# A change to a kernel

A Trainium2 kernel in Tile. Each change is traced through the code before it is run; then its result is given, and at the end why.

## The inputs

From the reference program:

~~~python
kernel_name = 'mk_seq_preln_d1_jaxref_r8_61decb'
_drawn_inputs = setup_inputs
def setup_inputs(seed: int=0):
    np.random.seed(seed)
    _w = jnp.asarray
    def _L0_attn_setup():
        import jax, jax.numpy as jnp
        import numpy as np
        import math
        NH, NKV, D = (32, 8, 128)
        def _alibi_slopes(n):
            cp2 = 2 ** math.floor(math.log2(n))
            base = 2.0 ** (-8.0 / cp2)
            slopes = base ** np.arange(1, cp2 + 1, dtype=np.float32)
            if cp2 != n:
                extra_base = 2.0 ** (-4.0 / cp2)
                extra = extra_base ** np.arange(1, 1 + 2 * (n - cp2), 2, dtype=np.float32)
                slopes = np.concatenate([slopes, extra])
            return slopes.astype(np.float32)
        key = jax.random.key(seed)
        k1, k2, k3 = jax.random.split(key, 3)
        B, S, H = (4, 128, 512)
        qkv_out = NH * D + 2 * NKV * D
        return {'hidden_states': jax.random.normal(k1, (B, S, H), jnp.float32) * 0.02, 'w_qkv': jax.random.normal(k2, (H, qkv_out), jnp.float32) * 0.02, 'w_o': jax.random.normal(k3, (NH * D, H), jnp.float32) * 0.02}
    _L0_attn_in = _L0_attn_setup()
    def _L0_ffn_setup():
        import jax, jax.numpy as jnp
        import numpy as np
        IN_F = 512
        OUT_F = 512
        N_CLUSTERS = 64
        THRESHOLD = 0.01
        TEMPERATURE = 0.1
        BATCH, SEQ = (4, 256)
        key = jax.random.key(seed)
        k1, k2, k3, k4, k5 = jax.random.split(key, 5)
        s = 1.0 / np.sqrt(IN_F)
        return {'input': jax.random.normal(k1, (BATCH, SEQ, IN_F), dtype=jnp.float32), 'weight': jax.random.normal(k2, (OUT_F, IN_F), dtype=jnp.float32) * s, 'bias': jax.random.uniform(k3, (OUT_F,), dtype=jnp.float32, minval=-s, maxval=s), 'centroids': jax.random.normal(k4, (N_CLUSTERS, IN_F), dtype=jnp.float32) * s, 'assignments': jax.random.randint(k5, (OUT_F,), 0, N_CLUSTERS, dtype=jnp.int32)}
    _L0_ffn_in = _L0_ffn_setup()
    _d = {'L0_attn_hidden_states': _L0_attn_in['hidden_states'], 'L0_attn_w_qkv': _L0_attn_in['w_qkv'], 'L0_attn_w_o': _L0_attn_in['w_o'], 'L0_ffn_weight': _L0_ffn_in['weight'], 'L0_ffn_bias': _L0_ffn_in['bias'], 'L0_ffn_centroids': _L0_ffn_in['centroids'], 'L0_ffn_assignments': _L0_ffn_in['assignments']}
    _x0 = _d['L0_attn_hidden_states']
    _d['L0_attn_hidden_states'] = jax.random.normal(jax.random.fold_in(jax.random.key(seed), 1), (8, 256, 512), dtype=_x0.dtype)
    del _x0
    return _d
def setup_inputs(seed=0):
    import zlib
    import numpy as np
    out = dict(_drawn_inputs(seed))
    spreads = {}
    factors = {'L0_ffn_bias': 3.354}
    for name, (base, spread) in spreads.items():
        noise = np.random.default_rng([zlib.crc32(name.encode()), seed]).standard_normal(out[name].shape)
        drawn = base * np.exp(spread * noise) if base else spread * noise
        out[name] = jnp.asarray(drawn.astype(out[name].dtype))
    for name, factor in factors.items():
        out[name] = (out[name] * factor).astype(out[name].dtype)
    return out
~~~

## The kernel

This version passes the check below.

~~~python
import math
from contextlib import ExitStack
import numpy as np
import concourse.bass as bass
import concourse.bacc as bacc
import concourse.tile as tile
from concourse import mybir
from concourse.bass import ts
from concourse.bass_utils import run_bass_kernel_spmd
from concourse.masks import make_identity
from concourse._compat import with_exitstack
F32 = mybir.dt.float32
I32 = mybir.dt.int32
AF = mybir.ActivationFunctionType
ALU = mybir.AluOpType
AX = mybir.AxisListType
PSUM = bass.MemoryType.PSUM
B, S, H = 8, 256, 512
NH, NKV, D = 32, 8, 128
G = NH // NKV
NCL = 64
P = 128
NC_H = H // P
PT_TOK = 2 * S
NPAIR = B // 2
TPP = PT_TOK // P
NT = B * S // P
EPS = 1e-5
THRESHOLD = 0.01
TEMPERATURE = 0.1
MASKED = 3.0e38
X2_BUFS = 8
def alibi_slopes(n):
    base = 2.0 ** (-8.0 / n)
    return [float(s) for s in base ** np.arange(1, n + 1, dtype=np.float32)]
def sqrt_distances():
    k = np.arange(P)[:, None]
    q = np.arange(S)[None, :]
    d = np.where(q >= k, np.sqrt(np.maximum(q - k, 0).astype(np.float32)), np.float32(MASKED))
    return np.ascontiguousarray(d.astype(np.float32))
@with_exitstack
def block_kernel(
    ctx: ExitStack,
    tc: tile.TileContext,
    x: bass.AP,
    w_qkv: bass.AP,
    w_o: bass.AP,
    w_ffn_t: bass.AP,
    ffn_bias: bass.AP,
    centroids_t: bass.AP,
    assignments: bass.AP,
    dist: bass.AP,
    out: bass.AP,
):
    nc = tc.nc
    xf = x.flatten_outer_dims()
    of = out.flatten_outer_dims()
    slopes = alibi_slopes(NH)
    ctx.enter_context(tc.manual_schedule())
    const = ctx.enter_context(tc.tile_pool(name="const", bufs=1))
    wpool = ctx.enter_context(tc.tile_pool(name="w", bufs=1))
    work = ctx.enter_context(tc.tile_pool(name="work", bufs=1))
    small = ctx.enter_context(tc.tile_pool(name="small", bufs=4))
    dram = ctx.enter_context(tc.tile_pool(name="dram", bufs=4, space=bass.MemoryType.DRAM))
    p_acc = ctx.enter_context(tc.tile_pool(name="p_acc", bufs=3, space=PSUM))
    p_long = ctx.enter_context(tc.tile_pool(name="p_long", bufs=1, space=PSUM))
    p_sc = ctx.enter_context(tc.tile_pool(name="p_sc", bufs=2, space=PSUM))
    p_tp = ctx.enter_context(tc.tile_pool(name="p_tp", bufs=1, space=PSUM))
    x2_hbm = [dram.tile([PT_TOK, H], F32, tag=f"x2_hbm{p}", name=f"x2_hbm{p}", bufs=1) for p in range(NPAIR - 2)]
    y_hbm = [dram.tile([PT_TOK, H], F32, tag=f"y_hbm{p}", name=f"y_hbm{p}", bufs=1) for p in range(NPAIR - 2)]
    alibi_hbm = [dram.tile([P, G * S], F32, tag=f"al_hbm{kv}", name=f"al_hbm{kv}", bufs=1) for kv in range(NKV)]
    sub = ALU.subtract
    gp, ve = nc.gpsimd.tensor_tensor, nc.vector.tensor_tensor
    def a_side(raw, s1, s2, s4):
        return dict(A11=raw[0], A12=raw[1], A21=raw[2], A22=raw[3], S1=s1, S2=s2, S3=raw[2], S4=s4)
    def b_side(raw, t1, t2, t4):
        return dict(B11=raw[0], B12=raw[1], B21=raw[2], B22=raw[3], T1=t1, T2=t2, T3=raw[1], T4=t4)
    def a_sums(tt, a, which="S1 S2 S3 S4"):
        for s in which.split():
            if callable(a[s]):
                a[s] = a[s]()
            if s == "S1":
                tt(a["S1"], a["A21"], a["A22"], ALU.add)
            elif s == "S2":
                tt(a["S2"], a["S1"], a["A11"], sub)
            elif s == "S3":
                tt(a["S3"], a["A11"], a["A21"], sub)
            else:
                tt(a["S4"], a["A12"], a["S2"], sub)
    def b_sums(tt, b, which="T1 T2 T3 T4"):
        for s in which.split():
            if callable(b[s]):
                b[s] = b[s]()
            if s == "T1":
                tt(b["T1"], b["B12"], b["B11"], sub)
            elif s == "T2":
                tt(b["T2"], b["B22"], b["T1"], sub)
            elif s == "T3":
                tt(b["T3"], b["B22"], b["B12"], sub)
            else:
                tt(b["T4"], b["B21"], b["T2"], sub)
    FACTORS = {1: ("A11", "B11"), 2: ("A12", "B21"), 3: ("S4", "B22"), 4: ("A22", "T4"),
               5: ("S1", "T1"), 6: ("S2", "T2"), 7: ("S3", "T3")}
    def strassen(name, tag, a, b, pairs, c, n):
        ps = {}
        def product(i, bank, first):
            mms = pairs(a[FACTORS[i][0]], b[FACTORS[i][1]])
            for j, (cols, lhsT, rhs) in enumerate(mms):
                nc.tensor.matmul(bank[:, cols], lhsT=lhsT, rhs=rhs, start=first and j == 0,
                                 stop=j == len(mms) - 1, skip_group_check=True)
        def like(bank, x):
            return bank[:, :n] if len(x.shape) == 2 else bank[:, :n].rearrange("p (e t) -> p e t", e=x.shape[1])
        def step(i):
            if i in (1, 5):
                pool, t = (p_long, tag) if i == 1 else (p_acc, "acc")
                ps[i] = pool.tile([P, 512], F32, tag=t, name=f"ps_{name}{'ac'[i == 5]}")
            if i in (1, 6, 7, 4):
                product(i, ps[1], i == 1)
                x = c[{1: 0, 6: 1, 7: 3, 4: 2}[i]]
                nc.scalar.copy(x, like(ps[1], x))
            elif i == 2:
                bank = p_acc.tile([P, 512], F32, tag="acc", name=f"ps_{name}b")
                product(2, bank, True)
                nc.vector.tensor_add(c[0], c[0], like(bank, c[0]))
            elif i == 5:
                product(5, ps[5], True)
                nc.vector.tensor_add(c[3], c[3], like(ps[5], c[3]))
            else:
                product(3, ps[5], False)
                nc.vector.tensor_add(c[1], c[1], like(ps[5], c[1]))
        return step
    x2 = {}
    def load_x2(t):
        x2[t] = work.tile([P, H], F32, tag="x2", name=f"x2_{t}", bufs=X2_BUFS)
        nc.sync.dma_start(x2[t], xf[ts(t, P), :])
    xn_sb = {}
    wv, wk, wq, wo = {}, {}, {}, {}
    HH = H // 2
    def load_wv(p, half, behind=None):
        w = wpool.tile([P, NC_H, 512], F32, tag="wv", name="wv")
        if behind is not None:
            nc.gpsimd.tensor_copy(w[:, 0, :1], behind[:, 0, :1])
        nc.sync.dma_start(
            w, w_qkv[:, (NH + NKV) * D + half * 512 : (NH + NKV) * D + (half + 1) * 512]
            .rearrange("(c p) n -> p c n", p=P))
        wv[p, half] = [w[:, 2 * k : 2 * k + 2, ts(m, HH)] for m in range(2) for k in range(2)]
    def load_w_ffn():
        w = wpool.tile([P, NC_H, H + NCL], F32, tag="wv", name="w_ffn")
        nc.sync.dma_start(w[:, :, :H], w_ffn_t.rearrange("(c p) n -> p c n", p=P))
        nc.sync.dma_start(w[:, :, H:], centroids_t.rearrange("(c p) n -> p c n", p=P))
        return w
    def load_wk(p, j):
        w = wpool.tile([P, NC_H, 2 * D], F32, tag="wk", name="wk")
        nc.sync.dma_start(
            w, w_qkv[:, (NH + 2 * j) * D : (NH + 2 * j + 2) * D].rearrange("(c p) n -> p c n", p=P))
        wk[p, j] = [w[:, 2 * k : 2 * k + 2, ts(m, D)] for m in range(2) for k in range(2)]
    def sum_weights(tt, blocks, at, n, which="S1 S2 S3 S4"):
        s = wpool.tile([P, 3, 2, n], F32, tag="e_t", name="e_t")
        blocks[at] = a_side(blocks[at], *(s[:, j] for j in range(3)))
        a_sums(tt, blocks[at], which)
    def load_wq(g):
        kv = g % NKV
        w = wpool.tile([P, NC_H, G * D], F32, tag="wq", name="wq", bufs=2)
        nc.sync.dma_start(
            w, w_qkv[:, kv * G * D : (kv + 1) * G * D].rearrange("(c p) n -> p c n", p=P))
        v = w.rearrange("p (k c) (e m d) -> p k c e m d", k=2, e=2, m=2)
        s = [lambda n=n, b=b: wpool.tile([P, 2, 2, D], F32, tag=f"wq_{n}", name=f"wq_{n}", bufs=b)
             for n, b in (("s1", 2), ("s2", 1), ("s4", 1))]
        wq[g] = a_side([v[:, k, :, :, m, :] for m in range(2) for k in range(2)], *s)
    def load_wo(g):
        kv = g % NKV
        w = wpool.tile([P, 2, 2, 2, HH], F32, tag="wo", name="wo", bufs=2)
        nc.sync.dma_start(
            w.rearrange("p e k n c -> p (e k) (n c)"),
            w_o[kv * G * D : (kv + 1) * G * D, :].rearrange("(h p) n -> p h n", p=P))
        t = [lambda n=n, b=b: wpool.tile([P, 2, HH], F32, tag=f"wo_{n}", name=f"wo_{n}", bufs=b)
             for n, b in (("t1", 2), ("t2", 1), ("t4", 1))]
        wo[g] = b_side([w[:, :, k, n, :] for k in range(2) for n in range(2)], *t)
    for i in range(TPP):
        load_x2(i)
    load_wk(0, 0)
    load_wq(0)
    eps = const.tile([P, 1], F32, name="eps")
    nc.gpsimd.memset(eps, EPS)
    ones = const.tile([P, P], F32, name="ones")
    nc.gpsimd.memset(ones, 1.0)
    ident = const.tile([P, P], F32, name="ident")
    make_identity(nc, ident)
    dist_sb = const.tile([P, S], F32, name="dist_sb")
    nc.gpsimd.dma_start(dist_sb, dist)
    hits_any = const.tile([P, NCL], F32, name="hits_any")
    nc.vector.memset(hits_any, 0.0)
    bias_bc = const.tile([P, H], F32, name="bias_bc")
    def norm_stats(*tiles):
        n = len(tiles)
        mv = small.tile([P, 2, 2], F32, tag="mv", name="mv", bufs=2)[:, :n]
        for j, t in enumerate(tiles):
            stats = small.tile([P, 6], F32, tag="stats", name=f"stats_{t}")
            nc.vector.bn_stats(stats, x2[t])
            nc.vector.bn_aggr(mv[:, j], stats)
        return mv, tiles
    def norm_root(found):
        mv, tiles = found
        rstd = small.tile([P, 2], F32, tag="rstd", name="rstd", bufs=2)[:, : len(tiles)]
        nc.scalar.activation(rstd, mv[:, :, 1], AF.Sqrt, bias=eps)
        return mv, tiles, rstd
    def norm_scale(found):
        mv, tiles, rstd = found
        nc.vector.reciprocal(rstd, rstd)
        shift = small.tile([P, 2], F32, tag="shift", name="shift", bufs=2)[:, : len(tiles)]
        nc.vector.scalar_tensor_tensor(shift, mv[:, :, 0], -1.0, rstd, ALU.mult, ALU.mult)
        return tiles, rstd, shift
    def norm_write(found, tags=("xn", "xn")):
        tiles, rstd, shift = found
        for j, t in enumerate(tiles):
            xn = xn_sb[t] = work.tile([P, H], F32, tag=tags[j], name=f"xn_{t}", bufs=2)
            nc.scalar.activation(xn, x2[t], AF.Identity, bias=shift[:, j : j + 1], scale=rstd[:, j : j + 1])
    def normalise(found, tags=("xn", "xn")):
        norm_write(norm_scale(norm_root(found)), tags)
    def transpose_into(dst, xn, t, tp=None, copy=nc.scalar.copy):
        if tp is None:
            tp = p_tp.tile([P, 512], F32, tag="tp", name=f"tpx_{t}")
        for c in range(NC_H):
            nc.tensor.transpose(tp[:, ts(c, P)], xn[:, ts(c, P)], ident)
        copy(dst, tp.rearrange("p (c q) -> p c q", c=NC_H))
    xT = {}
    xB = {}
    def norm_tile(p, i, **kw):
        if i == 0:
            xT[p] = work.tile([P, NC_H, PT_TOK], F32, tag="xT", name="xT", bufs=2)
        t = p * TPP + i
        transpose_into(xT[p][:, :, ts(i, P)], xn_sb[t], t, **kw)
    def sum_x(p, which):
        if p in xB:
            b_sums(ve, xB[p], which)
            return
        s = work.tile([P, 3, 2, S], F32, tag="xT_t", name="xT_t")
        xB[p] = b_side([xT[p][:, 2 * k : 2 * k + 2, ts(n, S)] for k in range(2) for n in range(2)],
                       *(s[:, j] for j in range(3)))
        b_sums(ve, xB[p], which)
    kT_sb, qT_sb, v_sb = {}, {}, {}
    def project_v(p, half, i):
        if i == 0:
            v_sb[p, half] = work.tile([P, TPP, 512], F32, tag="v", name="v", bufs=2)
        v = v_sb[p, half]
        return strassen("v", "aw", wv[p, half], xB[p],
                        lambda w, x: [(slice(0, HH), x[:, c, ts(i, P)], w[:, c, :]) for c in range(2)],
                        [v[:, n * 2 + i, ts(m, HH)] for m in range(2) for n in range(2)], HH)
    def project_k(p, j):
        kT = kT_sb[p, j] = work.tile([P, 2, PT_TOK], F32, tag="kT", name="kT", bufs=2)
        return strassen("k", "aw", wk[p, j], xB[p],
                        lambda w, x: [(slice(0, S), w[:, c, :], x[:, c, :]) for c in range(2)],
                        [kT[:, m, ts(n, S)] for m in range(2) for n in range(2)], S)
    def project_q(g):
        qT = qT_sb[g] = work.tile([P, G, PT_TOK], F32, tag="qT", name="qT", bufs=2)
        v = qT.rearrange("p (e m) t -> p e m t", m=2)
        return strassen("q", "aq", wq[g], xB[g // NKV],
                        lambda w, x: [(ts(e, S), w[:, c, e, :], x[:, c, :]) for e in range(2) for c in range(2)],
                        [v[:, :, m, ts(n, S)] for m in range(2) for n in range(2)], 512)
    bias_sb = {}
    def alibi_bias(g):
        p, kv = divmod(g, NKV)
        t = bias_sb[g] = work.tile([P, G, S], F32, tag="alibi", name="alibi", bufs=2)
        if p == 0:
            for h in range(G):
                nc.gpsimd.tensor_scalar(t[:, h, :], dist_sb, -slopes[kv * G + h], None, ALU.mult)
            nc.sync.dma_start(alibi_hbm[kv], t.rearrange("p h q -> p (h q)"))
        else:
            nc.sync.dma_start(t.rearrange("p h q -> p (h q)"), alibi_hbm[kv])
    K0, K1 = G * S, G * P
    J0, J1 = K0 // 32, K1 // 32
    s_sb, inv_sb, bc_sb = {}, {}, {}
    def scores(u, i):
        g, bb = divmod(u, 2)
        qT, kT = qT_sb[g], kT_sb[g // NKV, g % NKV // 2][:, g % 2, :]
        t0 = bb * S
        bias = bias_sb[g]
        if i == 0:
            s_sb[u] = work.tile([P, K0 + K1], F32, tag="s", name="s", bufs=3)
        s = s_sb[u]
        sc = p_sc.tile([P, 512], F32, tag="sc", name="sc")
        if i < 2:
            hh = 2 * i
            nc.tensor.matmul(sc, lhsT=kT[:, t0 : t0 + P], rhs=qT[:, hh : hh + 2, t0 : t0 + S],
                             start=True, stop=True)
            nc.vector.scalar_tensor_tensor(
                s[:, hh * S : (hh + 2) * S], sc, D ** -0.5,
                bias[:, hh : hh + 2, :].rearrange("p h q -> p (h q)"), ALU.mult, ALU.add)
        else:
            nc.tensor.matmul(sc, lhsT=kT[:, t0 + P : t0 + S], rhs=qT[:, :, t0 + P : t0 + S],
                             start=True, stop=True)
            nc.vector.scalar_tensor_tensor(
                s[:, K0:].rearrange("p (h q) -> p h q", h=G), sc.rearrange("p (h q) -> p h q", h=G),
                D ** -0.5, bias[:, :, :P], ALU.mult, ALU.add)
    def over_keys(s, r, which, op):
        a, b = which * J0, 2 * J0 + which * J1
        first, second = r[:, a : a + J0], r[:, b : b + J1]
        nc.vector.tensor_reduce(first, s[:, :K0].rearrange("p (j q) -> p j q", q=32), AX.X, op, apply_transpose=True)
        nc.vector.tensor_reduce(second, s[:, K0:].rearrange("p (j q) -> p j q", q=32), AX.X, op, apply_transpose=True)
        late = first.rearrange("p (h i) -> p h i", h=G)[:, :, 4:8]
        nc.vector.tensor_tensor(late, late, second.rearrange("p (h i) -> p h i", h=G), op)
    def over_quadrants(u, r, has_max, has_sum):
        lo, hi = (0 if has_max else J0), (2 * J0 if has_sum else J0)
        tp = p_tp.tile([P, 512], F32, tag="tp", name="tp_r")
        nc.tensor.transpose(tp[:hi, :P], r[:, :hi], ident)
        row = small.tile([2 * J0, 32], F32, tag="row", name="row", bufs=2)
        for on, a, op in ((has_max, 0, ALU.max), (has_sum, J0, ALU.add)):
            if on:
                nc.vector.tensor_reduce(row[a : a + J0], tp[a : a + J0, :P].rearrange("j (c q) -> j q c", q=32),
                                        AX.X, op)
        if has_sum:
            nc.vector.reciprocal(row[J0:], row[J0:])
        hbm = dram.tile([2 * J0, 32], F32, tag="row_hbm", name="row_hbm")
        nc.sync.dma_start(hbm[lo:hi], row[lo:hi])
        for on, i in ((has_max, 0), (has_sum, 1)):
            if on:
                if i == 0 or u == 0:
                    bc_sb[u] = work.tile([P, 2, G, S], F32, tag="bc", name="bc")
                to = bc_sb[min(u, NU - 1)][:, i if u < NU else 0]
                if i == 1:
                    inv_sb[u - 1] = to
                nc.sync.dma_start(to.rearrange("p h q -> p (h q)"),
                                  hbm[ts(i, J0)].rearrange("j q -> (j q)").partition_broadcast(P))
    def subtract_max(u, i):
        s, mx = s_sb[u], bc_sb[u][:, 0]
        if i == 0:
            k0 = s[:, :K0].rearrange("p (h q) -> p h q", h=G)
            gp(k0, k0, mx, sub)
        else:
            k1 = s[:, K0:].rearrange("p (h q) -> p h q", h=G)
            ve(k1, k1, mx[:, :, P:], sub)
    o_sb = {}
    def attend(u, e):
        g, bb = divmod(u, 2)
        p, kv = divmod(g, NKV)
        v = v_sb[p, kv // 4]
        vc = ts(kv % 4, D)
        i0 = bb * 2
        pT, inv = s_sb[u], inv_sb[u]
        if e == 0:
            oT = work.tile([P, 2, 2, 2, P], F32, tag="oT", name="oT")
            o_s = work.tile([P, 3, 2, P], F32, tag="o_s", name="o_s")
            o_sb[u] = oT, a_side([oT[:, :, k, m, :] for m in range(2) for k in range(2)],
                                 *(o_s[:, j] for j in range(3)))
        oT = o_sb[u][0]
        hh = 2 * e
        av = p_acc.tile([P, 512], F32, tag="acc", name="av")
        av3 = av.rearrange("p (h q) -> p h q", h=2)
        nc.tensor.matmul(av, lhsT=v[:, i0, vc], rhs=pT[:, hh * S : (hh + 2) * S], start=True, stop=False)
        nc.tensor.matmul(av3[:, :, P:S], lhsT=v[:, i0 + 1, vc],
                         rhs=pT[:, K0 + hh * P : K0 + (hh + 2) * P].rearrange("p (h q) -> p h q", h=2),
                         start=False, stop=True)
        ve(oT[:, e].rearrange("p k m q -> p k (m q)"), av3, inv[:, hh : hh + 2, :], ALU.mult)
    late_adds = []
    def project_out(u):
        direct = u == NU - 1
        g, bb = divmod(u, 2)
        a, b = o_sb[u][1], wo[g]
        t = g // NKV * TPP + bb * 2
        c11, c12, c21, c22 = (x2[t + m][:, ts(n, HH)] for m in range(2) for n in range(2))
        snap = None if direct else work.tile([P, 3, HH], F32, tag="snap", name="snap")
        ps = {}
        def product(i, bank, first):
            x, y = a[FACTORS[i][0]], b[FACTORS[i][1]]
            for e in range(2):
                nc.tensor.matmul(bank[:, :HH], lhsT=x[:, e, :], rhs=y[:, e, :], start=first and e == 0,
                                 stop=e == 1, skip_group_check=True)
        def step(i):
            if i in (1, 6, 7, 4):
                if i == 1:
                    ps[1] = p_long.tile([P, 512], F32, tag="aw", name="ps_oa")
                product(i, ps[1], i == 1)
                if i == 4:
                    nc.vector.tensor_add(c21, c21, ps[1][:, :HH])
                else:
                    j, c = {1: (0, c11), 6: (1, c12), 7: (2, c22)}[i]
                    if direct:
                        nc.vector.tensor_add(c, c, ps[1][:, :HH])
                        return
                    nc.scalar.copy(snap[:, j], ps[1][:, :HH])
                    late_adds.append((c, snap[:, j]))
            elif i == 2:
                bank = p_acc.tile([P, 512], F32, tag="acc", name="ps_ob")
                product(2, bank, True)
                nc.vector.tensor_add(c11, c11, bank[:, :HH])
            else:
                if i == 5:
                    ps[5] = p_acc.tile([P, 512], F32, tag="acc", name="ps_oc")
                product(i, ps[5], i == 5)
                c = c22 if i == 5 else c12
                nc.vector.tensor_add(c, c, ps[5][:, :HH])
        return step
    def flush_adds():
        for c, s in late_adds:
            gp(c, c, s, ALU.add)
        late_adds.clear()
    y_sb, xnT_sb, stores = {}, {}, []
    def ffn_transpose(t, tag="xnT", **kw):
        xnT_sb[t] = work.tile([P, NC_H, P], F32, tag=tag, name=f"xnT_{tag}")
        transpose_into(xnT_sb[t], xn_sb[t], t, **kw)
    ffn_sb = {}
    SPLIT = (1, 2, 3)
    def ffn_product(t, w, at, n, bank, chunks=range(NC_H)):
        for c in chunks:
            nc.tensor.matmul(bank[:, :n], lhsT=xnT_sb[t][:, c, :], rhs=w[:, c, at : at + n],
                             start=c == 0, stop=c == NC_H - 1)
    def ffn_logits_product(t, w_ffn, pool=p_sc, tag="sc"):
        lg = pool.tile([P, 512], F32, tag=tag, name="lg")
        ffn_product(t, w_ffn, H, NCL, lg)
        ffn_sb[t] = lg[:, :NCL]
    def ffn_dense(t, w_ffn, chunks=range(NC_H), pool=p_acc, tag="acc"):
        if 0 in chunks:
            y_sb[t] = [pool.tile([P, 512], F32, tag=tag, name="ps_f")]
        ffn_product(t, w_ffn, 0, H, y_sb[t][0], chunks)
    def ffn_second(t, w_ffn):
        second = p_sc.tile([P, 512], F32, tag="sc", name="ps_lg")
        ffn_product(t, w_ffn, HH, HH + NCL, second)
        ffn_sb[t] = second[:, HH : HH + NCL]
        y_sb[t] = [None, second[:, :HH]]
    def ffn_first(t, w_ffn):
        first = p_acc.tile([P, 512], F32, tag="acc", name="ps_f")
        ffn_product(t, w_ffn, 0, HH, first)
        y_sb[t][0] = first[:, :HH]
    def ffn_max(t):
        lg = ffn_sb[t]
        nmax = small.tile([P, 1], F32, tag="cmax", name="cmax")
        nc.vector.tensor_reduce(nmax, lg, AX.X, ALU.max, negate=True)
        nc.vector.tensor_scalar(nmax, nmax, 1.0 / TEMPERATURE, None, ALU.mult)
        ffn_sb[t] = lg, nmax
    def ffn_exp(t, e=None):
        lg, nmax = ffn_sb[t]
        if e is None:
            e = small.tile([P, NCL], F32, tag="e", name="e", bufs=3)
        esum = small.tile([P, 1], F32, tag="esum", name="esum")
        nc.scalar.activation(e, lg, AF.Exp, bias=nmax, scale=1.0 / TEMPERATURE, accum_out=esum)
        ffn_sb[t] = e, esum
    def ffn_bias_add(t, y=None):
        if y is None:
            y = work.tile([P, H], F32, tag="y", name="y", bufs=2)
        n = H // len(y_sb[t])
        for h, ps in enumerate(y_sb[t]):
            nc.vector.tensor_add(y[:, ts(h, n)], ps, bias_bc[:, ts(h, n)])
        y_sb[t] = y
    def ffn_hits(t):
        e, esum = ffn_sb[t]
        nc.vector.reciprocal(esum, esum)
        nc.vector.tensor_scalar(e, e, esum, THRESHOLD, ALU.mult, ALU.is_gt)
        nc.vector.tensor_tensor(hits_any, hits_any, e, ALU.max)
    def ffn_qsel(t):
        qsel = small.tile([P, 1], F32, tag="qsel", name="qsel")
        nc.vector.tensor_reduce(qsel, ffn_sb[t][0], AX.X, ALU.max)
        ffn_sb[t] = qsel
    def ffn_end(t):
        p, i = divmod(t, TPP)
        y, qsel = y_sb[t], ffn_sb[t]
        if t in SPLIT:
            nc.vector.tensor_scalar(y, y, qsel, None, ALU.mult)
        else:
            nc.vector.scalar_tensor_tensor(y, y, qsel, x2[t], ALU.mult, ALU.add)
        if p < NPAIR - 2:
            stores.append((y_hbm[p][ts(i, P), :], y))
            stores.append((x2_hbm[p][ts(i, P), :], x2[t]))
    NG = NPAIR * NKV
    NU = 2 * NG
    SPP = 2 * NKV
    onehot = const.tile([NCL, H], F32, name="onehot")
    def load_assignments():
        asg = work.tile([NCL, H], I32, tag="y", name="asg", bufs=2)
        nc.sync.dma_start(asg, assignments.partition_broadcast(NCL))
        return asg
    def onehot_of_columns(asg):
        wrap = work.tile([NCL, H], F32, tag="y", name="wrap", bufs=2)
        nc.vector.tensor_copy(onehot, asg)
        nc.vector.tensor_scalar(wrap, onehot, 0.0, float(NCL), ALU.is_lt, ALU.mult)
        nc.vector.tensor_add(onehot, onehot, wrap)
        nc.vector.tensor_scalar(onehot, onehot, 0.0, float(NCL - 1), ALU.max, ALU.min)
        cid_i = const.tile([NCL, 1], I32, name="cid_i")
        nc.gpsimd.iota(cid_i, pattern=[[0, 1]], base=0, channel_multiplier=1)
        cid = const.tile([NCL, 1], F32, name="cid")
        nc.vector.tensor_copy(cid, cid_i)
        nc.vector.tensor_scalar(onehot, onehot, cid, None, ALU.is_equal)
    warm = small.tile([P, 1], F32, tag="qsel", name="warm")
    nc.scalar.activation(warm, eps, AF.Sqrt)
    tp1 = p_sc.tile([P, 512], F32, tag="sc", name="tpx_1")
    tp2 = p_sc.tile([P, 512], F32, tag="sc", name="tpx_2")
    for i in range(14):
        nc.tensor.matmul(tp1[:, :P], lhsT=ones, rhs=ones, start=True, stop=True)
    found01 = norm_stats(0, 1)
    normalise(found01)
    found23 = norm_stats(2, 3)
    norm_tile(0, 0)
    sum_x(0, "")
    found23 = norm_root(found23)
    norm_tile(0, 1, tp=tp1, copy=nc.vector.tensor_copy)
    norm_write(norm_scale(found23), tags=("y", "y"))
    alibi_bias(0)
    sum_weights(gp, wk, (0, 0), D, "S1")
    load_wv(0, 0, wk[0, 0]["S1"])
    a_sums(gp, wk[0, 0], "S2 S3 S4")
    a_sums(gp, wq[0], "S1 S2")
    load_wq(1)
    load_wo(0)
    nc.sync.dma_start(bias_bc, ffn_bias.partition_broadcast(P))
    k, q = project_k(0, 0), project_q(0)
    k(1)
    norm_tile(0, 2, tp=tp2, copy=nc.vector.tensor_copy)
    norm_tile(0, 3)
    k(2)
    sum_x(0, "T1 T2 T3 T4")
    a_sums(gp, wq[0], "S3 S4")
    q(1), q(2), k(6), k(7), k(5), k(4), k(3)
    sum_weights(ve, wv, (0, 0), HH)
    q(6), q(7), q(5), q(4), q(3)
    a_sums(gp, wq[1], "S1 S2 S3")
    w_ffn = None
    y_late = None
    back = []
    last = NT - TPP
    first_late = last - TPP
    found = None
    for u in range(NU + 2):
        g, bb = divmod(u, 2)
        p, kv = divmod(g, NKV)
        slot = u % SPP
        own, old, out_ = u < NU, 0 < u <= NU, u >= 2
        more_q, more_p = own and g + 1 < NG, own and p + 1 < NPAIR
        r = small.tile([P, 2 * (J0 + J1)], F32, tag="r", name="r", bufs=2) if own or old else None
        nothing = lambda i: None
        if own:
            scores(u, 0)
            scores(u, 1)
        flush_adds()
        if bb == 0 and g >= 1:
            b_sums(gp, wo[g - 1], "T2 T4")
        if 0 < u < NU:
            subtract_max(u - 1, 0)
        e, qq = nothing, nothing
        if own and slot in (0, 1, 8, 9):
            e = project_v(p, slot // 8, bb)
        elif own and slot in (3, 7, 11):
            e = project_k(p, (slot + 1) // 4)
        elif more_p and slot == 15:
            e = project_k(p + 1, 0)
        if more_q:
            if bb == 0:
                q = project_q(g + 1)
            qq = q
        ww = {}
        def w(*steps):
            for i in steps:
                if out_:
                    if i == 1:
                        ww[0] = project_out(u - 2)
                    ww[0](i)
        t_ffn = None
        if own and 3 <= slot < 7 and 0 < p < NPAIR - 1:
            t_ffn = (p - 1) * TPP + slot - 3
        if u >= NU - 2:
            t_ffn = first_late + u - (NU - 2)
        def f(part):
            if t_ffn is not None:
                if part == 0:
                    ffn_transpose(t_ffn)
                elif part == 1:
                    ffn_second(t_ffn, w_ffn)
                elif part == 1.5:
                    ffn_first(t_ffn, w_ffn)
                    ffn_max(t_ffn)
                    ffn_exp(t_ffn)
                elif part == 2:
                    ffn_bias_add(t_ffn, y_late[:, t_ffn % TPP, :] if t_ffn >= first_late else None)
                else:
                    ffn_hits(t_ffn)
                    ffn_qsel(t_ffn)
                    ffn_end(t_ffn)
        t_norm = None
        if more_p and slot in (10, 11):
            t_norm = (p + 1) * TPP + 2 * (slot - 10)
        elif own and p > 0 and slot in (2, 4) and p < NPAIR - 1:
            t_norm = (p - 1) * TPP + slot - 2
        elif u in (NU - 3, NU - 1):
            t_norm = (NPAIR - 2) * TPP + u - (NU - 3)
            if u == NU - 3:
                found_late = norm_stats(t_norm + 2, t_norm + 3)
        def norm(part):
            nonlocal found
            if t_norm is not None:
                found = (lambda _: norm_stats(t_norm, t_norm + 1), norm_root, norm_scale, norm_write)[part](found)
        def max_and_old():
            scores(u, 2)
            over_keys(s_sb[u], r, 0, ALU.max)
            if old:
                subtract_max(u - 1, 1)
            if u > 0 and slot in (0, 8):
                a_sums(ve, wv[p, slot // 8], "S3 S4")
        def more_sums():
            if more_p and slot == 14:
                sum_x(p + 1, "T3 T4")
        def exp_old():
            if old:
                nc.scalar.activation(s_sb[u - 1], s_sb[u - 1], AF.Exp)
        def sum_old():
            if old:
                over_keys(s_sb[u - 1], r, 1, ALU.add)
        alone = u == 0 or NU - 2 <= u < NU
        def rows_max():
            if alone:
                over_quadrants(u, r, True, False)
        def rows():
            if old:
                over_quadrants(u, r, own and not alone, True)
        def behind_rows():
            f(3)
            norm(2)
            if own and (slot == 7 or slot == 15 and more_p):
                sum_weights(ve, wv, (p, 1) if slot == 7 else (p + 1, 0), HH, "S1 S2")
            if more_p and slot == 13:
                sum_x(p + 1, "T1 T2")
        def av(i):
            if out_:
                attend(u - 2, i)
                if i == 1:
                    a_sums(gp, o_sb[u - 2][1])
        def x(i):
            if more_p and slot in (11, 12):
                norm_tile(p + 1, 2 * (slot - 11) + i)
        if bb == 0 and own:
            qq(1), e(1), max_and_old(), e(2), f(0), av(0), e(6), exp_old(), av(1), more_sums(), f(1), rows_max(), f(1.5), e(7), qq(2)
            if u == 4:
                onehot_of_columns(asg)
            f(2), norm(0), e(5), e(4), qq(6), e(3), x(0), w(1), x(1), sum_old(), w(5, 6), norm(1), qq(7), w(2)
            rows(), behind_rows(), w(7, 3), norm(3), w(4)
        elif u < NU - 1:
            e(1), qq(4), e(2), max_and_old(), f(0), e(6), av(0), exp_old(), e(7), av(1), f(1), f(1.5), e(5), qq(5)
            f(2), norm(0), e(4), e(3), x(0), w(1), x(1), sum_old(), w(5, 6), norm(1), qq(3), w(2)
            rows(), behind_rows()
            if u == NU - 3:
                found_late = norm_scale(norm_root(found_late))
            w(7, 3), norm(3), w(4)
        elif own:
            max_and_old(), f(0), av(0), exp_old(), av(1), rows_max(), f(1), f(1.5)
            f(2), w(1), sum_old(), w(5, 6), w(2)
            rows(), subtract_max(u, 0), subtract_max(u, 1)
            w(7)
            norm_write(found_late)
            nc.scalar.activation(s_sb[u], s_sb[u], AF.Exp)
            w(3), w(4)
            t_old = t_ffn
        elif bb == 0:
            sum_old(), av(0), av(1), f(0), f(1), rows()
            ffn_hits(t_old), ffn_qsel(t_old), ffn_end(t_old)
            f(1.5), w(1, 5), f(2), w(6, 2, 7)
            flush_adds()
            w(3, 4), f(3)
            found = norm_root(norm_stats(last, last + 1))
        else:
            av(0), f(0), norm_write(norm_scale(found), tags=("y", "y")), av(1), f(1)
            ffn_max(t_ffn), ffn_exp(t_ffn)
            w(1, 2, 5, 6, 3)
            found = norm_root(norm_stats(last + 2))
            w(7)
            ffn_transpose(last, "bc"), ffn_transpose(last + 1, "snap")
            norm_write(norm_scale(found))
            w(4)
            normalise(norm_stats(last + 3))
            ffn_first(t_ffn, w_ffn), f(2), f(3)
        for dst, src in stores:
            nc.sync.dma_start(dst, src)
        stores.clear()
        if bb == 0:
            if own and g + 2 < NG:
                load_wq(g + 2)
            if more_q:
                alibi_bias(g + 1)
                a_sums(gp, wq[g + 1], "S4")
            if slot in (2, 6, 10) and own or more_p and slot == 14:
                sum_weights(gp, wk, (p + (slot == 14), (slot + 2) // 4 % 4), D)
        else:
            if own and g + 2 < NG:
                a_sums(gp, wq[g + 2], "S1 S2 S3")
            if own:
                b_sums(gp, wo[g], "T1 T3")
            if more_q:
                load_wo(g + 1)
        if own and slot in (0, 4, 8):
            load_wk(p, slot // 4 + 1)
        if more_p and slot == 12:
            load_wk(p + 1, 0)
        if own and slot == 1 and 0 < p < NPAIR - 1 or u == NU - 6:
            w_ffn = load_w_ffn()
        if own and slot == (6 if 0 < p < NPAIR - 1 else 4):
            load_wv(p, 1)
        if more_p and slot == 10:
            load_wv(p + 1, 0)
        if more_p and slot == 8:
            for i in range(TPP):
                load_x2((p + 1) * TPP + i)
        if u == 2:
            asg = load_assignments()
        if u == NU - 3:
            y_late = work.tile([P, TPP, H], F32, tag="v", name="y_late", bufs=2)
        if u == NU:
            for i, (tag, pool) in enumerate((("xT", work), ("wq", wpool))):
                both = []
                for hbm in (x2_hbm[i], y_hbm[i]):
                    t = pool.tile([P, TPP, H], F32, tag=tag, name=f"back_{tag}", bufs=2)
                    nc.sync.dma_start(t, hbm.rearrange("(i p) h -> p i h", p=P))
                    both.append(t)
                back.append(both)
            y_last = [work.tile([P, 2, H], F32, tag=tag, name=f"y_{tag}", bufs=2) for tag in ("kT", "alibi")]
    y_of = lambda i: y_last[i // 2][:, i % 2, :]
    ffn_logits_product(last, w_ffn, p_long, "aq")
    ffn_transpose(last + 2, copy=nc.vector.tensor_copy)
    ffn_logits_product(last + 1, w_ffn)
    ffn_max(last), ffn_exp(last)
    ffn_transpose(last + 3, "o_s", tp=p_acc.tile([P, 512], F32, tag="acc", name="tpx_late"), copy=nc.vector.tensor_copy)
    ffn_max(last + 1), ffn_exp(last + 1)
    ffn_logits_product(last + 2, w_ffn), ffn_logits_product(last + 3, w_ffn)
    ffn_max(last + 2), ffn_exp(last + 2)
    ffn_hits(last)
    ffn_max(last + 3), ffn_exp(last + 3, work.tile([P, NCL], F32, tag="kT", name="e_last", bufs=2))
    ffn_dense(last, w_ffn, (0, 1))
    for i in (1, 2, 3):
        ffn_hits(last + i)
    cnt = p_tp.tile([P, 512], F32, tag="tp", name="cnt")
    nc.tensor.matmul(cnt[:NCL, :P], lhsT=hits_any, rhs=ones, start=True, stop=True)
    csel = work.tile([NCL, P], F32, tag="oT", name="csel")
    nc.vector.tensor_scalar(csel, cnt[:NCL, :P], 0.0, None, ALU.is_gt)
    ffn_dense(last + 1, w_ffn, (0,))
    rsel = p_tp.tile([P, 512], F32, tag="tp", name="rsel")
    nc.tensor.matmul(rsel, lhsT=csel, rhs=onehot, start=True, stop=True)
    ffn_dense(last, w_ffn, (2, 3))
    for i in (2, 3, 0):
        ffn_qsel(last + i)
    for i in (2, 3):
        nc.scalar.activation(y_of(i), bias_bc, AF.Copy, scale=ffn_sb[last + i])
        gp(y_of(i), y_of(i), x2[last + i], ALU.add)
    ffn_qsel(last + 1)
    ffn_dense(last + 1, w_ffn, (1, 2, 3))
    rsel_sb = work.tile([P, H], F32, tag="s", name="rsel_sb", bufs=3)
    nc.scalar.copy(rsel_sb, rsel)
    ffn_dense(last + 2, w_ffn, pool=p_long, tag="aw")
    ffn_dense(last + 3, w_ffn)
    for t in SPLIT:
        xt, yt = back[0][0][:, t, :], back[0][1][:, t, :]
        gp(yt, yt, rsel_sb, ALU.mult)
        gp(xt, xt, yt, ALU.add)
        nc.gpsimd.dma_start(of[ts(t, P), :], xt)
    xt, yt = back[1]
    nc.vector.copy_predicated(xt, rsel.bitcast(I32).unsqueeze(1).to_broadcast([P, TPP, H]), yt)
    nc.scalar.dma_start(of[PT_TOK : 2 * PT_TOK, :].rearrange("(i p) h -> p i h", p=P), xt)
    for n, t in enumerate((8, 9, 10, last, 11, last + 1, 0, last + 2, last + 3)):
        p, i = divmod(t, TPP)
        if t in (last, last + 1):
            ffn_bias_add(t, y_of(i)), ffn_end(t)
        if t >= last + 2:
            nc.vector.scalar_tensor_tensor(y_of(i), y_sb[t][0], ffn_sb[t], y_of(i), ALU.mult, ALU.add)
        if p < NPAIR - 2:
            xt, yt = back[p][0][:, i, :], back[p][1][:, i, :]
        else:
            xt, yt = x2[t], y_of(i) if t >= last else y_sb[t]
        nc.vector.copy_predicated(xt, rsel.bitcast(I32), yt)
        (nc.sync if n % 2 == 0 else nc.scalar).dma_start(of[ts(t, P), :], xt)
def kernel(**inputs):
    arrays = {
        "x": np.ascontiguousarray(inputs["L0_attn_hidden_states"]),
        "w_qkv": np.ascontiguousarray(inputs["L0_attn_w_qkv"]),
        "w_o": np.ascontiguousarray(inputs["L0_attn_w_o"]),
        "w_ffn_t": np.ascontiguousarray(np.asarray(inputs["L0_ffn_weight"]).T),
        "ffn_bias": np.ascontiguousarray(inputs["L0_ffn_bias"]),
        "centroids_t": np.ascontiguousarray(np.asarray(inputs["L0_ffn_centroids"]).T),
        "assignments": np.ascontiguousarray(inputs["L0_ffn_assignments"]),
        "dist": sqrt_distances(),
    }
    nc = bacc.Bacc("TRN2", target_bir_lowering=False, num_devices=1)
    args = [
        nc.dram_tensor(f"in_{name}", a.shape, mybir.dt.from_np(a.dtype), kind="ExternalInput").ap()
        for name, a in arrays.items()
    ]
    args.append(nc.dram_tensor("out_0", (B, S, H), F32, kind="ExternalOutput").ap())
    with tile.TileContext(nc) as tc:
        block_kernel(tc, *args)
    r = run_bass_kernel_spmd(nc, [{f"in_{name}": a for name, a in arrays.items()}], core_ids=[0])
    return r.results[0]["out_0"]
~~~

## The check

Each version is built for the chip and then run in the instruction-level simulator with its race detector on. The run must end, and the outputs must be finite and agree with the reference within bounds. A version can fail by a data race, a semaphore race, a deadlock, NaN or inf, wrong values, a read of memory that it has not written, or a refusal by the build. The simulator fills memory that was never written with NaN and refuses most reads of bytes that still belong to an earlier tile. Tile gives a tile its slot at its first write; tiles of one tag take their slots in the order in which the code first writes them, while other ready work may be reordered; a deadlock over slots is found when the kernel is built.

## Change 1, to the kernel above

~~~diff
--- before.py
+++ after.py
@@ -111,9 +111,12 @@
         def like(bank, x):
             return bank[:, :n] if len(x.shape) == 2 else bank[:, :n].rearrange("p (e t) -> p e t", e=x.shape[1])
         def step(i):
-            if i in (1, 5):
+            if i in (1, "5p") or i == 5 and 5 not in ps:
+                at = 1 if i == 1 else 5
                 pool, t = (p_long, tag) if i == 1 else (p_acc, "acc")
-                ps[i] = pool.tile([P, 512], F32, tag=t, name=f"ps_{name}{'ac'[i == 5]}")
+                ps[at] = pool.tile([P, 512], F32, tag=t, name=f"ps_{name}{'ac'[at == 5]}")
+                if at == 5:
+                    product(5, ps[5], True)
             if i in (1, 6, 7, 4):
                 product(i, ps[1], i == 1)
                 x = c[{1: 0, 6: 1, 7: 3, 4: 2}[i]]
@@ -123,9 +126,8 @@
                 product(2, bank, True)
                 nc.vector.tensor_add(c[0], c[0], like(bank, c[0]))
             elif i == 5:
-                product(5, ps[5], True)
                 nc.vector.tensor_add(c[3], c[3], like(ps[5], c[3]))
-            else:
+            elif i == 3:
                 product(3, ps[5], False)
                 nc.vector.tensor_add(c[1], c[1], like(ps[5], c[1]))
         return step
@@ -210,10 +212,13 @@
         shift = small.tile([P, 2], F32, tag="shift", name="shift", bufs=2)[:, : len(tiles)]
         nc.vector.scalar_tensor_tensor(shift, mv[:, :, 0], -1.0, rstd, ALU.mult, ALU.mult)
         return tiles, rstd, shift
-    def norm_write(found, tags=("xn", "xn")):
+    def norm_write(found, tags=("xn", "xn"), by_vector=False):
         tiles, rstd, shift = found
         for j, t in enumerate(tiles):
             xn = xn_sb[t] = work.tile([P, H], F32, tag=tags[j], name=f"xn_{t}", bufs=2)
+            if by_vector:
+                nc.vector.tensor_scalar(xn, x2[t], rstd[:, j : j + 1], shift[:, j : j + 1], ALU.mult, ALU.add)
+                continue
             nc.scalar.activation(xn, x2[t], AF.Identity, bias=shift[:, j : j + 1], scale=rstd[:, j : j + 1])
     def normalise(found, tags=("xn", "xn")):
         norm_write(norm_scale(norm_root(found)), tags)
@@ -485,14 +490,15 @@
     tp2 = p_sc.tile([P, 512], F32, tag="sc", name="tpx_2")
     for i in range(14):
         nc.tensor.matmul(tp1[:, :P], lhsT=ones, rhs=ones, start=True, stop=True)
-    found01 = norm_stats(0, 1)
-    normalise(found01)
+    found0 = norm_root(norm_stats(0))
+    found1 = norm_root(norm_stats(1))
+    norm_write(norm_scale(found0))
+    norm_write(norm_scale(found1), by_vector=True)
     found23 = norm_stats(2, 3)
     norm_tile(0, 0)
     sum_x(0, "")
-    found23 = norm_root(found23)
-    norm_tile(0, 1, tp=tp1, copy=nc.vector.tensor_copy)
-    norm_write(norm_scale(found23), tags=("y", "y"))
+    norm_tile(0, 1, tp=tp1)
+    norm_write(norm_scale(norm_root(found23)), tags=("y", "y"))
     alibi_bias(0)
     sum_weights(gp, wk, (0, 0), D, "S1")
     load_wv(0, 0, wk[0, 0]["S1"])
@@ -502,15 +508,15 @@
     load_wo(0)
     nc.sync.dma_start(bias_bc, ffn_bias.partition_broadcast(P))
     k, q = project_k(0, 0), project_q(0)
-    k(1)
+    k(1), k(2)
     norm_tile(0, 2, tp=tp2, copy=nc.vector.tensor_copy)
     norm_tile(0, 3)
-    k(2)
-    sum_x(0, "T1 T2 T3 T4")
+    sum_x(0, "T1 T2")
     a_sums(gp, wq[0], "S3 S4")
-    q(1), q(2), k(6), k(7), k(5), k(4), k(3)
-    sum_weights(ve, wv, (0, 0), HH)
-    q(6), q(7), q(5), q(4), q(3)
+    q(1), q(2)
+    sum_x(0, "T3 T4")
+    k("5p"), q(6), k(6), q(7), k(7), k(5), q(4), k(4)
+    q_first = q
     a_sums(gp, wq[1], "S1 S2 S3")
     w_ffn = None
     y_late = None
@@ -532,10 +538,10 @@
         flush_adds()
         if bb == 0 and g >= 1:
             b_sums(gp, wo[g - 1], "T2 T4")
-        if 0 < u < NU:
+        if 1 < u < NU:
             subtract_max(u - 1, 0)
         e, qq = nothing, nothing
-        if own and slot in (0, 1, 8, 9):
+        if own and u > 0 and slot in (0, 1, 8, 9):
             e = project_v(p, slot // 8, bb)
         elif own and slot in (3, 7, 11):
             e = project_k(p, (slot + 1) // 4)
@@ -589,7 +595,7 @@
         def max_and_old():
             scores(u, 2)
             over_keys(s_sb[u], r, 0, ALU.max)
-            if old:
+            if u > 1:
                 subtract_max(u - 1, 1)
             if u > 0 and slot in (0, 8):
                 a_sums(ve, wv[p, slot // 8], "S3 S4")
@@ -597,7 +603,7 @@
             if more_p and slot == 14:
                 sum_x(p + 1, "T3 T4")
         def exp_old():
-            if old:
+            if u > 1:
                 nc.scalar.activation(s_sb[u - 1], s_sb[u - 1], AF.Exp)
         def sum_old():
             if old:
@@ -624,7 +630,16 @@
         def x(i):
             if more_p and slot in (11, 12):
                 norm_tile(p + 1, 2 * (slot - 11) + i)
-        if bb == 0 and own:
+        if u == 0:
+            k(3), max_and_old()
+            sum_weights(ve, wv, (0, 0), HH, "")
+            e = project_v(0, 0, 0)
+            q_first("5p"), e(1), e(2), q_first(5), q_first(3), rows_max()
+            a_sums(ve, wv[0, 0])
+            qq(1), e(6), qq(2), e(7), e(5), qq(6), e(4), e(3), qq(7)
+            subtract_max(0, 0), subtract_max(0, 1)
+            nc.scalar.activation(s_sb[0], s_sb[0], AF.Exp)
+        elif bb == 0 and own:
             qq(1), e(1), max_and_old(), e(2), f(0), av(0), e(6), exp_old(), av(1), more_sums(), f(1), rows_max(), f(1.5), e(7), qq(2)
             if u == 4:
                 onehot_of_columns(asg)
@@ -647,23 +662,32 @@
             w(3), w(4)
             t_old = t_ffn
         elif bb == 0:
-            sum_old(), av(0), av(1), f(0), f(1), rows()
+            sum_old(), av(0), f(0), av(1), f(1), rows()
+            ffn_first(t_ffn, w_ffn), w(1, 5)
+            ffn_max(t_ffn), ffn_exp(t_ffn)
+            f(2), w(6)
+            flush_adds()
             ffn_hits(t_old), ffn_qsel(t_old), ffn_end(t_old)
-            f(1.5), w(1, 5), f(2), w(6, 2, 7)
+            w(2, 7)
             flush_adds()
-            w(3, 4), f(3)
-            found = norm_root(norm_stats(last, last + 1))
+            w(3, 4)
+            found = norm_stats(last, last + 1)
+            t_old = t_ffn
         else:
-            av(0), f(0), norm_write(norm_scale(found), tags=("y", "y")), av(1), f(1)
+            av(0), f(0)
+            found = norm_scale(norm_root(found))
+            av(1), norm_write(found, tags=("y", "y")), f(1)
+            ffn_hits(t_old), ffn_qsel(t_old), ffn_end(t_old)
             ffn_max(t_ffn), ffn_exp(t_ffn)
             w(1, 2, 5, 6, 3)
             found = norm_root(norm_stats(last + 2))
             w(7)
-            ffn_transpose(last, "bc"), ffn_transpose(last + 1, "snap")
+            ffn_transpose(last, "bc")
+            ffn_transpose(last + 1, "snap", tp=p_long.tile([P, 512], F32, tag="aq", name="tpx_late"))
             norm_write(norm_scale(found))
             w(4)
             normalise(norm_stats(last + 3))
-            ffn_first(t_ffn, w_ffn), f(2), f(3)
+            ffn_first(t_ffn, w_ffn)
         for dst, src in stores:
             nc.sync.dma_start(dst, src)
         stores.clear()
@@ -709,58 +733,69 @@
                 back.append(both)
             y_last = [work.tile([P, 2, H], F32, tag=tag, name=f"y_{tag}", bufs=2) for tag in ("kT", "alibi")]
     y_of = lambda i: y_last[i // 2][:, i % 2, :]
-    ffn_logits_product(last, w_ffn, p_long, "aq")
-    ffn_transpose(last + 2, copy=nc.vector.tensor_copy)
-    ffn_logits_product(last + 1, w_ffn)
+    copy = nc.vector.tensor_copy
+    ffn_logits_product(last, w_ffn)
+    ffn_transpose(last + 2, copy=copy)
+    ffn_bias_add(last - 1, y_late[:, TPP - 1, :])
+    ffn_logits_product(last + 1, w_ffn, p_long, "aq")
+    ffn_transpose(last + 3, "o_s", tp=p_acc.tile([P, 512], F32, tag="acc", name="tpx_late"), copy=copy)
     ffn_max(last), ffn_exp(last)
-    ffn_transpose(last + 3, "o_s", tp=p_acc.tile([P, 512], F32, tag="acc", name="tpx_late"), copy=nc.vector.tensor_copy)
     ffn_max(last + 1), ffn_exp(last + 1)
-    ffn_logits_product(last + 2, w_ffn), ffn_logits_product(last + 3, w_ffn)
+    ffn_logits_product(last + 2, w_ffn, p_long, "aw"), ffn_logits_product(last + 3, w_ffn)
+    ffn_hits(last - 1), ffn_qsel(last - 1)
     ffn_max(last + 2), ffn_exp(last + 2)
-    ffn_hits(last)
+    ffn_hits(last), ffn_hits(last + 1)
     ffn_max(last + 3), ffn_exp(last + 3, work.tile([P, NCL], F32, tag="kT", name="e_last", bufs=2))
     ffn_dense(last, w_ffn, (0, 1))
-    for i in (1, 2, 3):
-        ffn_hits(last + i)
+    ffn_hits(last + 2), ffn_hits(last + 3)
     cnt = p_tp.tile([P, 512], F32, tag="tp", name="cnt")
     nc.tensor.matmul(cnt[:NCL, :P], lhsT=hits_any, rhs=ones, start=True, stop=True)
+    for i in (0, 1):
+        ffn_qsel(last + i)
     csel = work.tile([NCL, P], F32, tag="oT", name="csel")
     nc.vector.tensor_scalar(csel, cnt[:NCL, :P], 0.0, None, ALU.is_gt)
-    ffn_dense(last + 1, w_ffn, (0,))
     rsel = p_tp.tile([P, 512], F32, tag="tp", name="rsel")
     nc.tensor.matmul(rsel, lhsT=csel, rhs=onehot, start=True, stop=True)
-    ffn_dense(last, w_ffn, (2, 3))
-    for i in (2, 3, 0):
+    ffn_end(last - 1)
+    for i in (2, 3):
         ffn_qsel(last + i)
-    for i in (2, 3):
-        nc.scalar.activation(y_of(i), bias_bc, AF.Copy, scale=ffn_sb[last + i])
-        gp(y_of(i), y_of(i), x2[last + i], ALU.add)
-    ffn_qsel(last + 1)
-    ffn_dense(last + 1, w_ffn, (1, 2, 3))
+    for i in range(TPP):
+        nc.vector.scalar_tensor_tensor(y_of(i), bias_bc, ffn_sb[last + i], x2[last + i], ALU.mult, ALU.add)
+    ffn_dense(last, w_ffn, (2, 3)), ffn_dense(last + 1, w_ffn), ffn_dense(last + 2, w_ffn)
+    for h, (pool, tag) in enumerate(((p_acc, "acc"), (p_sc, "sc"))):
+        half = pool.tile([P, 512], F32, tag=tag, name="ps_f")
+        ffn_product(last + 3, w_ffn, h * HH, HH, half)
+        y_sb[last + 3] = y_sb.get(last + 3, []) + [half[:, :HH]]
     rsel_sb = work.tile([P, H], F32, tag="s", name="rsel_sb", bufs=3)
-    nc.scalar.copy(rsel_sb, rsel)
-    ffn_dense(last + 2, w_ffn, pool=p_long, tag="aw")
-    ffn_dense(last + 3, w_ffn)
-    for t in SPLIT:
+    def choose(t, mask, xt, yt, queue, cols=slice(0, H)):
+        if t >= last:
+            for ps in y_sb[t] if len(y_sb[t]) == 1 else [y_sb[t][cols.start // HH]]:
+                nc.vector.scalar_tensor_tensor(yt[:, cols], ps, ffn_sb[t], yt[:, cols], ALU.mult, ALU.add)
+        nc.vector.copy_predicated(xt[:, cols], mask[:, cols].bitcast(I32), yt[:, cols])
+        queue.dma_start(of[ts(t, P), cols], xt[:, cols])
+    def choose_split(t, queue):
         xt, yt = back[0][0][:, t, :], back[0][1][:, t, :]
         gp(yt, yt, rsel_sb, ALU.mult)
         gp(xt, xt, yt, ALU.add)
-        nc.gpsimd.dma_start(of[ts(t, P), :], xt)
+        queue.dma_start(of[ts(t, P), :], xt)
+    sp, act = nc.sync, nc.scalar
+    choose(8, rsel, x2[8], y_sb[8], sp)
+    choose(9, rsel, x2[9], y_sb[9], sp)
+    nc.scalar.copy(rsel_sb, rsel)
+    choose(10, rsel_sb, x2[10], y_sb[10], act)
+    choose(11, rsel_sb, x2[11], y_sb[11], sp)
+    choose_split(SPLIT[0], act)
     xt, yt = back[1]
-    nc.vector.copy_predicated(xt, rsel.bitcast(I32).unsqueeze(1).to_broadcast([P, TPP, H]), yt)
-    nc.scalar.dma_start(of[PT_TOK : 2 * PT_TOK, :].rearrange("(i p) h -> p i h", p=P), xt)
-    for n, t in enumerate((8, 9, 10, last, 11, last + 1, 0, last + 2, last + 3)):
-        p, i = divmod(t, TPP)
-        if t in (last, last + 1):
-            ffn_bias_add(t, y_of(i)), ffn_end(t)
-        if t >= last + 2:
-            nc.vector.scalar_tensor_tensor(y_of(i), y_sb[t][0], ffn_sb[t], y_of(i), ALU.mult, ALU.add)
-        if p < NPAIR - 2:
-            xt, yt = back[p][0][:, i, :], back[p][1][:, i, :]
-        else:
-            xt, yt = x2[t], y_of(i) if t >= last else y_sb[t]
-        nc.vector.copy_predicated(xt, rsel.bitcast(I32), yt)
-        (nc.sync if n % 2 == 0 else nc.scalar).dma_start(of[ts(t, P), :], xt)
+    nc.vector.copy_predicated(xt, rsel_sb.bitcast(I32).unsqueeze(1).to_broadcast([P, TPP, H]), yt)
+    sp.dma_start(of[PT_TOK : 2 * PT_TOK, :].rearrange("(i p) h -> p i h", p=P), xt)
+    choose(0, rsel_sb, back[0][0][:, 0, :], back[0][1][:, 0, :], act)
+    choose_split(SPLIT[1], act)
+    choose(last, rsel_sb, x2[last], y_of(0), sp)
+    choose(last + 1, rsel_sb, x2[last + 1], y_of(1), sp)
+    choose_split(SPLIT[2], act)
+    choose(last + 2, rsel_sb, x2[last + 2], y_of(2), sp)
+    choose(last + 3, rsel_sb, x2[last + 3], y_of(3), act, slice(0, HH))
+    choose(last + 3, rsel_sb, x2[last + 3], y_of(3), sp, slice(HH, H))
 def kernel(**inputs):
     arrays = {
         "x": np.ascontiguousarray(inputs["L0_attn_hidden_states"]),
~~~

### Trace

1. Hunks in order.
- `strassen.step`: a key `"5p"` allocates `ps[5]` (tag `acc`) and runs product 5 early. Step 5 then only adds, and step 3 is unchanged.
- `norm_write`: optional `nc.vector.tensor_scalar`.
- Prologue: tiles 0 and 1 are normalised separately. `k(2)` moves before `norm_tile(0, 2)`, `T3 T4` come later, and `k(3)`, `q(5)`, `q(3)` leave the prologue.
- Loop: unit 0 gets its own branch, with subtract and exp of unit 0 inside. Guards become `u > 1`.
- Units NU and NU+1: FFN parts are reordered, and tile 13's transpose goes to bank `aq`.
- Tail: logits banks change, `ffn_end(last - 1)` is late, and dense products use tag `acc` plus two halves for tile 15. `choose` and `choose_split` replace the final loop.

2. Prologue statistics. `mv`, `rstd` and `shift` have 2 buffers. Tiles 0 and 1 take both, and the third `mv` comes after both `norm_scale` calls. The third `rstd` follows both `norm_write` calls. With n=1, `mv[:, :, 1]` is [128,1], matching `rstd[:, :1]`. The vector form computes x*rstd+shift with two fp32 [P,1] scalars. The Trainium skill's VectorE page asks that two such scalars share a dtype, which they do.

3. Does `k(2)` read tokens not yet transposed? Product 2 is A12 by B21. B21 is `xT[:, 2:4, 0:256]`, tiles 0 and 1, both copied by `norm_tile(0, 0)` and `norm_tile(0, 1, tp=tp1)`. Tiles 2 and 3 are not touched.

4. Sums. T1 and T2 precede `q(1), q(2)`. T3 overwrites B12 after T1 has read it, and no product takes B12. `k("5p")` needs S1 and T1, `k(6)` S2 and T2, `k(7)` S3 and T3, `k(4)` T4. Each is written earlier.

5. Does `scores(0, ·)` read unfinished projections? It precedes `k(3)`, `q_first(5)` and `q_first(3)`. It reads `kT[:, 0, 0:256]`, which is c[0], complete after products 1 and 2. It reads `qT` tokens 0:256, which are c[0] and c[2]. Product 4 writes c[2], and `q(4)` is in the prologue. Missing parts c[1] and c[3] are tokens 256:512, read first by unit 1 after all three steps.

6. Accumulation order. For q, `q_first("5p")` starts the bank, `q_first(5)` adds P5 to c[3] after `q(7)` copied it, and `q_first(3)` accumulates P3 with `first` False and adds P5+P3 to c[1]. For k the order is 5p, 6, 7, 5, 4, 3, with the same result. The PSUM page says a start clears bits of its own bank only, so products interleaved in other banks leave this sum alone.

7. Bank counts at unit 0, tag `acc`, 3 slots: k2, q2, k5; then q5 reuses k2, e2 reuses q2, and qq2 and e5 follow `k(3)` and `q_first(3)`. `aw` passes from `k(4)` to `e(1)`, `aq` from `q(4)` to `qq(1)`. Every release is written before its reuse.

8. Weight slots. `sum_weights(..., "")` names the `e_t` tile, first written by `a_sums(ve, wv[0, 0])`. The old `e_t`, holding wk's S4, is last read by `k(3)`, earlier. `project_v` is created after `wv[0, 0]` became a dict, so e(1) and e(2) find A11, A12, B11, B21. `wq_s2` passes to group 1 after `q(6)`. `wq_s4` is rewritten only at the end of unit 0, after `q_first(3)`.

9. Softmax of unit 0. `rows_max()` fills `bc_sb[0][:, 0]`, then both subtracts and the exp follow. Unit 1 skips them through `1 < u` and `u > 1`, and `sum_old` reads the exponentials. `rows()` at unit 1 makes `bc_sb[1]` in the one-buffer tag `bc` after the last read of `bc_sb[0]`. No unit is subtracted twice.

10. Units NU (64) and NU+1. `t_old` is 9, then 10. Both bias adds precede their `ffn_end`. `flush_adds` runs after w(6) and w(7), so x2[12] and x2[13] are complete before `norm_stats(last, last + 1)`. x2[14] is read after products 1, 2, 6, 5, 3, and x2[15] after 4 and 7. Tag `snap` is free because the last unit is direct. `aq` is free, its last q group being done.

11. Small tags. `e` has 3 buffers: e11, e12, e13 live, then `ffn_hits(last - 1), ffn_qsel(last - 1)` frees e11 before exp 14. The last exp uses tag `kT`. `qsel` has 4: 11, 12, 13 live, 11 released by `ffn_end(last - 1)`, then 14 and 15 make four. All of 8 to 15 reach `hits_any` before `cnt`.

12. Tail banks. `sc` holds the second half of tile 11 and logits 12; the bias add frees the former. Logits 13 use `aq`, logits 14 `aw`, logits 15 `sc`. `xnT` is reused by tile 14 after `ffn_first(11)`.

13. Tag `acc` in the tail: dense 12, 13 and 14 fill all three slots until their `choose` calls. Then the first half of tile 15 asks for `p_acc`, a fourth tile. Is that a deadlock? The product on TensorE waits for `choose(last, ...)`, whose vector instruction reads dense 12. Before it on VectorE stand the y_of sums and choose 8 to 11, back[1] and 0, needing `rsel`, `rsel_sb`, loaded tiles, qsel and, for 8 to 11, their `y_sb`, written earlier. None needs tile 15's product, and TensorE's products for 12 to 14 and `rsel` are all earlier in its stream. The second half in `sc` is read last. So no cycle exists between engines. A builder that walked all engines in one strict written order would refuse here. `tc.manual_schedule()`'s body is not printed, but ready work on other engines may be taken first, so the release can be reached.

14. Results. `y_of(i)` becomes bias*q + x2, then `choose` adds product*q, the earlier formula. Tile 15 has two banks, indexed by `cols.start // HH`, 0 and 1. The mask `rsel_sb` is a copy of 0.0/1.0 values with the same nonzero bits. SPLIT tiles 1 to 3 keep y*rsel + x, and tile 0 and back[1] use the predicated copy. Rows 0 to 15 are each stored once, tile 15 by disjoint column halves.

15. Does the scalar copy of `rsel` meet VectorE reads in one bank? The PSUM page calls even read against read a collision. Both are tracked accesses of one tile, which Tile serialises by bank. GpSimd touches `rsel_sb` only, in SBUF.

16. Weighing. Data flow holds everywhere followed. The riskiest new access is the fourth `acc` tile of step 13: it is written ahead of its release, but `choose(last, rsel_sb, x2[last], y_of(0), sp)` does not depend on it and frees the slot. A build-time deadlock there is the main alternative. The forecast is a pass.

Verdict before the run: it passes the check (chance of passing: 69 in 100).

### Result

The version passed the check. It also gave the right result on a Trainium2 chip.

## Why change 1 passed

A near version deadlocked:

~~~text
DeadlockException: Deadlock detected!
Tile qsel_8638 (needed by I-8639, InstTensorReduce from kernel.py::456) is waiting for a slot of tag 'qsel' (without tag= or offset=, a tile's tag is its name) of pool 'small' (bufs=4); all of that tag's slots are held by qsel_8597, qsel_8628, qsel_8630, qsel_8636.
Tile ps_f_8657 (needed by I-8658, InstMatmult from kernel.py::410) is waiting for a slot of tag 'acc' of pool 'p_acc' (bufs=3); all of that tag's slots are held by ps_f_8617, ps_f_8647, ps_f_8652.
If the tiles on a line above must be live at the same time, raise bufs= for their tag or give some of them another tag.
  line 816, in kernel: with tile.TileContext(nc) as tc:
~~~

From that version to this one:

~~~diff
--- before.py
+++ after.py
@@ -757,9 +757,9 @@
     rsel = p_tp.tile([P, 512], F32, tag="tp", name="rsel")
     nc.tensor.matmul(rsel, lhsT=csel, rhs=onehot, start=True, stop=True)
+    ffn_end(last - 1)
     for i in (2, 3):
         ffn_qsel(last + i)
     for i in range(TPP):
         nc.vector.scalar_tensor_tensor(y_of(i), bias_bc, ffn_sb[last + i], x2[last + i], ALU.mult, ALU.add)
-    ffn_end(last - 1)
     ffn_dense(last, w_ffn, (2, 3)), ffn_dense(last + 1, w_ffn), ffn_dense(last + 2, w_ffn)
     for h, (pool, tag) in enumerate(((p_acc, "acc"), (p_sc, "sc"))):
~~~

The tight place is tag `qsel`, with four slots in pool `small`. In the tail, `ffn_qsel` has written the scalars of tiles 11, 12 and 13 before `rsel`. The loop `for i in (2, 3)` then adds 14 and 15, which makes five scalars for four slots. Tile 11's scalar is last read by `ffn_end(last - 1)`. Here that call is written before the loop, so its slot is free when tile 15's reduce needs one; 12 to 15 then fill all four.

The near version wrote `ffn_end(last - 1)` after that loop and after the `y_of` sums. Its message has `qsel_8638` waiting on an `InstTensorReduce` while four tiles hold the tag. By count these are likely 11 to 14, with 15 waiting. The reduce and the releasing `scalar_tensor_tensor` are both VectorE work, and the release stood behind the reduce.

The `acc` line is likely a consequence. The dense products of 12, 13 and 14 hold three slots, and `ps_f_8657` is the first half of tile 15. The releasing `choose(last, ...)` stands further down the blocked VectorE stream. The same fourth request stays in the passing version, where VectorE reaches that `choose`.

The deciding rule, from the message and the code: under `tc.manual_schedule()`, where each engine keeps its written order, a tile needing a slot cannot get it if the last reader of every holder is written behind it on the same engine.

The trace in hindsight. The forecast was right. Step 11 decided it: it counted tiles 11, 12 and 13, released 11 at `ffn_end(last - 1)`, and reached four with 14 and 15. The near version's message confirms that count. Step 13 found the fourth `acc` request and traced its release through VectorE; the pass settles its doubt about a builder that walks all engines in one strict written order. Step 16 named `acc` as the riskiest place, while the move shown to break the build acts on `qsel`. Step 5 is wrong in one harmless point. It puts every `scores(0, ·)` before `k(3)`, but `scores(0, 2)` is written in `max_and_old()`, which follows `k(3)` in the branch of unit 0; only `scores(0, 0)` and `scores(0, 1)` precede it. All three read only c[0] of k, and c[0] and c[2] of q, so its conclusion stands. Steps 13 and 15 leaned on parts not printed: the body of `tc.manual_schedule()` and Tile's tracking of accesses to one bank.

To carry over. When a last reader is moved later than new tiles of its tag on the same engine, count the live tiles of that tag at each first write against `bufs`, and check that the read freeing a slot is written before the write that needs it.
